# Vector-engine wait guarding the shared product buffers in the pipelined correlation and output stages

A Trainium2 kernel in raw Bass, reviewed for correctness before it was run.

## The reference

~~~python
import numpy as np
import jax
import jax.numpy as jnp
def _softmax(x, axis=-1):
    return jax.nn.softmax(x, axis=axis)
def _gelu(x):
    return jax.nn.gelu(x, approximate=True)
def _silu(x):
    return jax.nn.silu(x)
def _sigmoid(x):
    return jax.nn.sigmoid(x)
def _layernorm(x, axis=-1, eps=1e-05):
    m = jnp.mean(x, axis=axis, keepdims=True)
    v = jnp.var(x, axis=axis, keepdims=True)
    return (x - m) / jnp.sqrt(v + eps)
def _scatter_add(tgt, idx, src, axis=0):
    return tgt.at[idx].add(src)
def _segment_sum(src, seg, n):
    return jax.ops.segment_sum(src, seg, n)
kernel_name = 'mk_xattn_ffn_d1_seqx_r2_6a9774'
def setup_inputs(seed: int=0):
    np.random.seed(seed)
    _w = jnp.asarray
    def _rec_inputs():
        import jax
        import jax.numpy as jnp
        _rk = jax.random.key(seed)
        x = -0.000125 + 0.9999 * jax.random.normal(jax.random.fold_in(_rk, 1), (8, 512, 2048), jnp.float32)
        _lenS = 512 - jax.random.randint(jax.random.fold_in(_rk, 7), (8,), 0, max(1, 512 // 4) + 1, jnp.int32)
        _lenS2 = 512 - jax.random.randint(jax.random.fold_in(_rk, 8), (8,), 0, max(1, 512 // 4) + 1, jnp.int32)
        _ctx_4096P = jax.random.normal(jax.random.fold_in(_rk, 11), (8, 16, 2048), jnp.float32)
        _ctx_4096c = jax.random.dirichlet(jax.random.fold_in(_rk, 511), 0.3 * jnp.ones((16,), jnp.float32), (8, 512))
        _ctx_4096t = jnp.einsum('bsk,bkd->bsd', _ctx_4096c, _ctx_4096P)
        _ctx_4096t = _ctx_4096t * jax.lax.rsqrt(jnp.mean(jnp.square(_ctx_4096t)) + 1e-12) * 0.953939
        ctx_4096 = -1.52775e-05 + 0.999936 * (_ctx_4096t + 0.3 * jax.random.normal(jax.random.fold_in(_rk, 611), (8, 512, 2048), jnp.float32))
        return (x, ctx_4096)
    x, ctx_4096 = _rec_inputs()
    def _L0_xattn_setup():
        import jax, jax.numpy as jnp
        import numpy as np
        H = 8
        C = 2
        def _autocorrelation(Q, K, V):
            B, L, D = Q.shape
            d = D // H
            q = Q.reshape(B, L, H, d).transpose(0, 2, 1, 3)
            k = K.reshape(B, L, H, d).transpose(0, 2, 1, 3)
            v = V.reshape(B, L, H, d).transpose(0, 2, 1, 3)
            qf = jnp.fft.fft(q, axis=2)
            kf = jnp.fft.fft(k, axis=2)
            corr = jnp.fft.ifft(qf * jnp.conj(kf), axis=2).real
            topk = int(C * np.log(L))
            w, idx = jax.lax.top_k(corr.transpose(0, 1, 3, 2), topk)
            w = jax.nn.softmax(w, axis=-1)
            pos = jnp.arange(L)[:, None]
            out = jnp.zeros_like(v)
            for i in range(topk):
                g = jnp.minimum(idx[:, :, None, :, i] + pos, L - 1)
                out = out + w[:, :, None, :, i] * jnp.take_along_axis(v, g, axis=2)
            return out.transpose(0, 2, 1, 3).reshape(B, L, D)
        key = jax.random.key(seed)
        k1, k2, k3 = jax.random.split(key, 3)
        B, L, D = (16, 256, 2048)
        Q = jax.random.normal(k1, (B, L, D), dtype=jnp.float32)
        K = jax.random.normal(k2, (B, L, D), dtype=jnp.float32)
        V = jax.random.normal(k3, (B, L, D), dtype=jnp.float32)
        return {'Q': Q, 'K': K, 'V': V}
    _L0_xattn_all = _L0_xattn_setup()
    _L0_xattn_in = {k: v for k, v in _L0_xattn_all.items() if k in ()}
    del _L0_xattn_all
    def _L0_ffn_setup():
        import jax, jax.numpy as jnp
        import numpy as np
        B, T, D_IN, D_OUT = (8, 1024, 2048, 2048)
        N_LORAS, RANK = (16, 32)
        SCALING = 1.0
        key = jax.random.key(seed)
        ks = jax.random.split(key, 8)
        std = 1.0 / D_IN ** 0.5
        x = jax.random.normal(ks[0], (B, T, D_IN), dtype=jnp.float32)
        idx = jax.random.randint(ks[1], (B,), 0, N_LORAS)
        gate = jax.nn.one_hot(idx, N_LORAS, dtype=jnp.float32)
        kernel = jax.random.normal(ks[2], (D_IN, D_OUT), dtype=jnp.float32) * std
        bias = jnp.zeros((D_OUT,), dtype=jnp.float32)
        lora_A = jax.random.normal(ks[3], (N_LORAS, RANK, D_IN), dtype=jnp.float32) * std
        lora_B = jax.random.normal(ks[4], (N_LORAS, D_OUT, RANK), dtype=jnp.float32) * 0.01
        lora_A_shared = jax.random.normal(ks[5], (RANK, D_IN), dtype=jnp.float32) * std
        lora_B_shared = jax.random.normal(ks[6], (D_OUT, RANK), dtype=jnp.float32) * 0.01
        return {'x': x, 'gate': gate, 'kernel': kernel, 'bias': bias, 'lora_A': lora_A, 'lora_B': lora_B, 'lora_A_shared': lora_A_shared, 'lora_B_shared': lora_B_shared}
    _L0_ffn_all = _L0_ffn_setup()
    _L0_ffn_in = {k: v for k, v in _L0_ffn_all.items() if k in ('gate', 'kernel', 'bias', 'lora_A', 'lora_B', 'lora_A_shared', 'lora_B_shared')}
    del _L0_ffn_all
    return {'x': x, 'ctx_4096': ctx_4096, 'L0_ffn_gate': _L0_ffn_in['gate'], 'L0_ffn_kernel': _L0_ffn_in['kernel'], 'L0_ffn_bias': _L0_ffn_in['bias'], 'L0_ffn_lora_A': _L0_ffn_in['lora_A'], 'L0_ffn_lora_B': _L0_ffn_in['lora_B'], 'L0_ffn_lora_A_shared': _L0_ffn_in['lora_A_shared'], 'L0_ffn_lora_B_shared': _L0_ffn_in['lora_B_shared']}
def reference(x, ctx_4096, L0_ffn_gate, L0_ffn_kernel, L0_ffn_bias, L0_ffn_lora_A, L0_ffn_lora_B, L0_ffn_lora_A_shared, L0_ffn_lora_B_shared):
    import jax
    import jax.numpy as jnp
    def _L0_xattn_ref(Q, K, V):
        import jax, jax.numpy as jnp
        import numpy as np
        H = 8
        C = 2
        def _autocorrelation(Q, K, V):
            B, L, D = Q.shape
            d = D // H
            q = Q.reshape(B, L, H, d).transpose(0, 2, 1, 3)
            k = K.reshape(B, L, H, d).transpose(0, 2, 1, 3)
            v = V.reshape(B, L, H, d).transpose(0, 2, 1, 3)
            qf = jnp.fft.fft(q, axis=2)
            kf = jnp.fft.fft(k, axis=2)
            corr = jnp.fft.ifft(qf * jnp.conj(kf), axis=2).real
            topk = int(C * np.log(L))
            w, idx = jax.lax.top_k(corr.transpose(0, 1, 3, 2), topk)
            w = jax.nn.softmax(w, axis=-1)
            pos = jnp.arange(L)[:, None]
            out = jnp.zeros_like(v)
            for i in range(topk):
                g = jnp.minimum(idx[:, :, None, :, i] + pos, L - 1)
                out = out + w[:, :, None, :, i] * jnp.take_along_axis(v, g, axis=2)
            return out.transpose(0, 2, 1, 3).reshape(B, L, D)
        return _autocorrelation(Q, K, V)
    def _L0_ffn_ref(x, gate, kernel, bias, lora_A, lora_B, lora_A_shared, lora_B_shared):
        import jax, jax.numpy as jnp
        import numpy as np
        B, T, D_IN, D_OUT = (8, 1024, 2048, 2048)
        N_LORAS, RANK = (16, 32)
        SCALING = 1.0
        base_out = jnp.matmul(x, kernel) + bias
        b = gate.shape[0]
        x_flat = x.reshape(b, -1, x.shape[-1])
        A_eff = jnp.einsum('bn,nri->bri', gate, lora_A)
        B_eff = jnp.einsum('bn,nor->bor', gate, lora_B)
        Ax = jnp.einsum('bri,bti->btr', A_eff, x_flat)
        delta_flat = jnp.einsum('bor,btr->bto', B_eff, Ax)
        Ax_s = jnp.einsum('ri,bti->btr', lora_A_shared, x_flat)
        delta_flat = delta_flat + jnp.einsum('or,btr->bto', lora_B_shared, Ax_s)
        delta = delta_flat.reshape(x.shape[:-1] + (kernel.shape[-1],))
        return base_out + (SCALING * delta).astype(base_out.dtype)
    x = x + _L0_xattn_ref(_layernorm(x, axis=-1), ctx_4096, ctx_4096)
    x = x + _L0_ffn_ref(_layernorm(x, axis=-1), L0_ffn_gate, L0_ffn_kernel, L0_ffn_bias, L0_ffn_lora_A, L0_ffn_lora_B, L0_ffn_lora_A_shared, L0_ffn_lora_B_shared)
    return x
_drawn_inputs = setup_inputs
def setup_inputs(seed=0):
    import zlib
    import numpy as np
    out = dict(_drawn_inputs(seed))
    spreads = {'L0_ffn_bias': (0.0, 0.1)}
    factors = {}
    for name, (base, spread) in spreads.items():
        noise = np.random.default_rng([zlib.crc32(name.encode()), seed]).standard_normal(out[name].shape)
        drawn = base * np.exp(spread * noise) if base else spread * noise
        out[name] = jnp.asarray(drawn.astype(out[name].dtype))
    for name, factor in factors.items():
        out[name] = (out[name] * factor).astype(out[name].dtype)
    return out
~~~

## The kernel before

This version deadlocked:

~~~text
DeadlockException: Deadlock detected!
simulate(): machine quiescent with 53 timeline(s) still parked — deadlock:
  core 0 I-1105: parked on SemWait { wait: SyncWait { sync_type: semaphore, id: 150, ant_name: Some("cprod"), wait_mode: sem_ge_imm, wait_value: Some(8), wait_reg: None }, receive_overhead_ns: 35 }
  core 0 I-1106: parked on DeviceAcquire { device: Engine { engine: Pool, component: WAIT_STAGE }, role: OTHER, parts: DeviceParts { mask: 65535, mode: 0 } }
  core 0 I-1108: parked on DeviceAcquire { device: Engine { engine: Pool, component: WAIT_STAGE }, role: OTHER, parts: DeviceParts { mask: 65535, mode: 0 } }
  core 0 I-1110: parked on DeviceAcquire { device: Engine { engine: Pool, component: WAIT_STAGE }, role: OTHER, parts: DeviceParts { mask: 65535, mode: 0 } }
  core 0 I-1112: parked on DeviceAcquire { device: Engine { engine: Pool, component: WAIT_STAGE }, role: OTHER, parts: DeviceParts { mask: 65535, mode: 0 } }
  core 0 I-1114: parked on DeviceAcquire { device: Engine { engine: Pool, component: WAIT_STAGE }, role: OTHER, parts: DeviceParts { mask: 65535, mode: 0 } }
  core 0 I-1116: parked on DeviceAcquire { device: Engine { engine: Pool, component: WAIT_STAGE }, role: OTHER, parts: DeviceParts { mask: 65535, mode: 0 } }
  core 0 I-1117: parked on DeviceAcquire { device: Engine { engine: Pool, component: WAIT_STAGE }, role: OTHER, parts: DeviceParts { mask: 65535, mode: 0 } }
[cut]
~~~

Parts that the change does not touch are left out, as marked.

~~~python
from contextlib import ExitStack
import concourse.bass as bass
import numpy as np
from concourse import mybir
FP32 = mybir.dt.float32
FP16 = mybir.dt.float16
F32R = mybir.dt.float32r
U32 = mybir.dt.uint32
ALU = mybir.AluOpType
ACT = mybir.ActivationFunctionType
AXX = mybir.AxisListType.X
P = 128
B, L, D = 8, 512, 2048
TT = L // P
GC = 512
GPB = D // GC
NG = B * GPB
CT = GC // P
HALF = L // 2
TOPK = int(2 * np.log(L))
NT = B * TT
KT = D // P
NL, RANK = 16, 32
NLT = NL * RANK // P
EPS = 1e-5
NEG = float(np.float32(-3.0e38))
WSCALE = 2.0 ** 14
TSCALE = 2.0 ** 10
QSCALE = 2.0 ** 9
HSCALE = 1024.0
AXSCALE = 2.0 ** -21
ER, EI, OR, OI = range(4)
TURN = (2, 3, 0, 1)
assert TT == 4 and GPB == 4 and CT == 4 and 8 < TOPK <= 16
def dft_tables():
    n = np.arange(HALF)[:, None].astype(np.float64)
# ... lines 37 to 60 left out
def later(b, i):
    return not (isinstance(b, int) and b == 0 and i == 0)
def build(nc, x, ctx, gateT, w, bias, lora_a, lora_bT, lora_as, lora_bsT, fwd_tab, inv_tab, eye, rank_sel, nyq_mask, fwd_pair, out):
    x2 = nc.dram_tensor("x2_scratch", [B, L, D + 1024], FP32).ap()[:, :, 0:D]
    beff = nc.dram_tensor("beff_scratch", [B * RANK, D], FP32).ap()
    w_pair = nc.dram_tensor("w_pair_scratch", [2, KT, P, D + 1024], FP16).ap()[:, :, :, 0:D]
    aeff = nc.dram_tensor("aeff_scratch", [B + 1, P, KT * RANK], FP32).ap()
# ... lines 68 to 73 left out
    with ExitStack() as outer:
        def sb(name, shape, dt=FP32, where=outer):
            return where.enter_context(nc.sbuf_tensor(name, shape, dt))
        def sem(name, where=outer):
            return where.enter_context(nc.semaphore(name))
# ... lines 79 to 89 left out
        ps = outer.enter_context(nc.psum_tensor("ps", [P, 8, 512], FP32))
# ... lines 91 to 273 left out
        with ExitStack() as st:
# ... lines 275 to 347 left out
            pair_sum = sem("pair_sum", st)
            op_sum = sem("op_sum", st)
            hi_sum = sem("hi_sum", st)
            out_spec = sem("out_spec", st)
# ... lines 352 to 366 left out
            with nc.Block() as block:
# ... lines 368 to 448 left out
                def _(pool):
# ... lines 450 to 482 left out
                    def out_sums(b, g):
# ... lines 484 to 486 left out
                        for h in range(2):
# ... lines 488 to 492 left out
                            pool.wait_ge(pair_sum, 4 * n + 2 * h + 1)
                            nc.gpsimd.tensor_tensor(op[:, 0, r, :], mr[:, 0, :], mr[:, 1, :], ALU.add).then_inc(op_sum, 1)
                            pool.wait_ge(pair_sum, 4 * n + 2 * h + 2)
                            nc.gpsimd.tensor_tensor(op[:, 0, i, :], mi[:, 0, :], mi[:, 1, :], ALU.subtract).then_inc(op_sum, 1)
                            if h == 0:
                                pool.wait_ge(oprod, 8 * n + 4)
                                nc.gpsimd.tensor_tensor(op[:, 1, r, :], mhr[:, 0, :], mhr[:, 1, :], ALU.add).then_inc(op_sum, 1)
                                nc.gpsimd.tensor_tensor(op[:, 1, i, :], mhi[:, 0, :], mhi[:, 1, :], ALU.subtract).then_inc(op_sum, 1)
                    def next_rows(b):
                        pool.wait_ge(ve_ok, b + 1)
# ... lines 503 to 506 left out
                    def step(b, g, more, lead, far, rows):
# ... lines 508 to 512 left out
                        out_sums(b, g)
                        if rows and g == GPB - 1:
                            next_rows(b)
                        if more:
# ... lines 517 to 544 left out
                def _(act):
                    def normalise(b, g):
                        k = g % 2
                        if g == 0 and later(b, g):
                            if not isinstance(b, int) or b > 1:
                                act.wait_ge(rsn_ok, 2 * b - 2)
# ... lines 551 to 611 left out
                    def divide_w(b, g):
                        m, bank = GPB * b + g, near(g)
                        act.wait_ge(rz_ok, m + 1)
                        for j in range(CT):
                            act.wait_ge(exp_ok, 4 * m + j + 1)
                            nc.scalar.activation(ps[:, bank + j, :], ps[:, bank + j, :], ACT.Copy, scale=rz[:, j:j + 1]).then_inc(w_scaled, 1)
                    def transposed_out(b, g):
                        n = GPB * b + g
                        if later(b, g):
                            act.wait_ge(w_spec, 8 * n)
                        for k in range(4):
                            act.wait_ge(wt_spec, 4 * n + k + 1)
                            nc.scalar.activation(wt[:, 0, k, :], ps[:, near(g) + k, :], ACT.Copy, scale=WSCALE).then_inc(wt_hi, 1)
                    def weights_high(b, g, h):
                        m = piece(b, g, h)
                        if not (isinstance(m, int) and m == 0):
                            act.wait_ge(s_wst, 32 * m)
                        act.wait_ge(s_wc, 16 * m + 16)
                        nc.scalar.activation(wch[:, :], wc[:, :], ACT.Copy, scale=w_scale[:, 0:1]).then_inc(wch_ok, 1)
                    def sum_of_weights(b, g):
                        n = GPB * b + g
                        act.wait_ge(s_wx, 16 * n + 16)
                        nc.scalar.activation(xrow[:, :], xrow[:, :], ACT.Abs, accum_out=wsum[:, bass.ds(n, 1)]).then_inc(wx_used, 1)
                    def step(b, g, more, lead, far, convert):
                        n = GPB * b + g
                        transposed_out(b, g)
                        if convert:
                            weights_high(b, g, 0)
                        if more:
                            high_of_q(*ahead(b, g, 2))
                        if lead:
                            turn_row(*ahead(b, g, 1))
                            corr_to_sbuf(*ahead(b, g, 1))
                        if more:
                            store_c(*ahead(b, g, 2), True)
                        if convert:
                            weights_high(b, g, 1)
                        else:
                            sum_of_weights(b, g)
                        if far:
                            normalise(*ahead(b, g, 3))
                        if lead:
                            exponentials(*ahead(b, g, 1), more)
                            sums_of_top(*ahead(b, g, 1))
                            divide_w(*ahead(b, g, 1))
                        if far:
                            high_of_u(*ahead(b, g, 3))
                    act.wait_ge(s_tabs, 64)
                    nc.scalar.activation(fth[:, :, :, :], ft[:, :, :, :], ACT.Copy).then_inc(tab_hi, 1)
                    normalise(0, 0)
                    high_of_u(0, 0)
                    high_of_q(0, 0)
                    normalise(0, 1)
                    store_c(0, 0, False)
                    high_of_u(0, 1)
                    high_of_q(0, 1)
                    turn_row(0, 0)
                    corr_to_sbuf(0, 0)
                    store_c(0, 1, False)
                    normalise(0, 2)
                    exponentials(0, 0, True)
                    sums_of_top(0, 0)
                    divide_w(0, 0)
                    high_of_u(0, 2)
                    for g in range(GPB):
                        step(0, g, True, True, True, False)
                    with act.Fori(1, B // 2) as b:
                        for g in range(GPB):
                            step(b, g, True, True, True, False)
                    act.wait_ge(scale_ok, 1)
                    for g in range(GPB):
                        step(B // 2, g, True, True, True, True)
                    with act.Fori(B // 2 + 1, B - 1) as b:
                        for g in range(GPB):
                            step(b, g, True, True, True, True)
                    for g in range(GPB):
                        step(B - 1, g, g + 2 < GPB, g + 1 < GPB, g + 3 < GPB, True)
                @block.tensor
                def _(pe):
                    def forward_u(bank, kind, k, part):
                        for r in range(2):
                            row = 2 * part + r
                            for i, (tab, val) in enumerate(((fth, uh[:, row, :]), (ftl, uh[:, row, :]), (fth, cgl[:, k, row, :]))):
                                last = nc.tensor.matmul(ps[:, bank, :], tab[:, r, kind, :], val, start=(r == 0 and i == 0), stop=(r == 1 and i == 2))
                        return last
                    def forward_pair(bank, kind, pair, part):
                        for k in range(2):
                            for i, (tab, val) in enumerate(((0, 0), (1, 0), (0, 1))):
                                last = nc.tensor.matmul(ps[:, bank, :], fp[:, tab, k, kind, :], pair[val][:, 2 * part + k, :],
                                                        start=(k == 0 and i == 0), stop=(k == 1 and i == 2))
                        return last
                    def c_spectrum(b, g):
                        m, k = GPB * b + g, g % 2
                        pe.wait_ge(u_lo, 2 * m + 1)
                        for i in range(4):
                            if later(b, g):
                                pe.wait_ge(corr_out, 4 * m - 3 + i)
                            forward_u(near(g) + i, i, k, 1).then_inc(c_spec, 1)
                    def a_spectrum(b, g):
                        m, k = GPB * b + g, g % 2
                        pe.wait_ge(u_lo, 2 * m + 2)
                        if later(b, g) and later(b, g - 1):
                            pe.wait_ge(oprod, 8 * m - 8)
                        elif later(b, g):
                            pe.wait_ge(cprod, 4)
                        for i in range(4):
                            forward_u(far_side(g) + i, i, k, 0).then_inc(a_spec, 1)
                    def q_spectrum(b, g):
                        m, k = GPB * b + g, g % 2
                        pe.wait_ge(q_lo, 2 * m + 2)
                        if not (later(b, g) and later(b, g - 1)):
                            pe.wait_ge(c_out, 4 * m + 4)
                        for i in range(4):
                            if later(b, g) and later(b, g - 1):
                                pe.wait_ge(out_add, 4 * m - 7 + i)
                            forward_pair(near(g) + i, i, (qh, ql[k]), i // 2).then_inc(q_spec, 1)
                    def transpose_w(b, g):
                        n = GPB * b + g
                        pe.wait_ge(w_ready, 4 * n + 4)
                        for k in range(4):
                            for j in range(CT):
                                last = nc.tensor.transpose(ps[:, near(g) + k, j * P:(j + 1) * P], wd[:, j, k * P:(k + 1) * P], ident[:, :])
                            last.then_inc(wt_spec, 1)
                    def weight_spectra(b, g, lead):
                        n = GPB * b + g
                        pe.wait_ge(wt_lo, 4 * n + 4)
                        for i in range(4):
                            forward_pair(near(g) + i, (ER, EI)[i % 2], (wt[:, 0], wt[:, 1]), i // 2).then_inc(w_spec, 1)
                        if lead:
                            pe.wait_ge(cprod, 4 * n + 8)
                        for i in range(4):
                            forward_pair(far_side(g) + i, (OR, OI)[i % 2], (wt[:, 0], wt[:, 1]), i // 2).then_inc(w_spec, 1)
                    def correlation(b, g):
                        m = GPB * b + g
                        pe.wait_ge(cp_turn, m + 1)
                        if later(b, g):
                            pe.wait_ge(oprod, 8 * m - 4)
                        else:
                            pe.wait_ge(v_add, 4)
                        for j in range(CT):
                            for h in range(2):
                                for i in range(2):
                                    s = 2 * h + i
                                    last = nc.tensor.matmul(ps[:, far_side(g) + j, h * HALF:(h + 1) * HALF], cp[:, s, j * P:(j + 1) * P],
                                                            it[:, s, :], start=(i == 0), stop=(i == 1))
                            last.then_inc(corr_spec, 1)
                    def output(b, g, more):
                        n = GPB * b + g
                        pe.wait_ge(hi_sum, 2 * n + 2)
                        for t in TURN:
                            if more:
                                pe.wait_ge(c_out, 4 * n + 8 + (1, 3, 4, 4)[TURN[t]])
                            pe.wait_ge(op_sum, 6 * n + (4 if t > 1 else 6))
                            for s in range(4):
                                last = nc.tensor.matmul(ps[:, near(g) + TURN[t], :], it[:, s, (t % 2) * P:(t % 2 + 1) * P], op[:, t // 2, s, :],
                                                        start=(s == 0), stop=(s == 3))
                            last.then_inc(out_spec, 1)
                    def step(b, g, more, lead):
                        transpose_w(b, g)
                        if lead:
                            q_spectrum(*ahead(b, g, 1))
                        weight_spectra(b, g, lead)
                        if lead:
                            correlation(*ahead(b, g, 1))
                        if more:
                            c_spectrum(*ahead(b, g, 2))
                            a_spectrum(*ahead(b, g, 2))
                        output(b, g, more)
                    pe.wait_ge(s_tabs, 64)
                    pe.wait_ge(tab_hi, 1)
                    pe.wait_ge(tab_lo, 1)
                    c_spectrum(0, 0)
                    a_spectrum(0, 0)
                    q_spectrum(0, 0)
                    correlation(0, 0)
                    c_spectrum(0, 1)
                    a_spectrum(0, 1)
                    for g in range(GPB):
                        step(0, g, True, True)
                    with pe.Fori(1, B - 1) as b:
                        for g in range(GPB):
                            step(b, g, True, True)
                    for g in range(GPB):
                        step(B - 1, g, g + 2 < GPB, g + 1 < GPB)
                @block.vector
                def _(dve):
                    def mix_v(b, g):
                        m, k, bank = GPB * b + g, g % 2, far_side(g)
                        dve.wait_ge(c_out, 4 * m + 4)
                        dve.wait_ge(a_spec, 4 * m + 4)
                        nc.vector.tensor_tensor(spe[:, k, 0, 0::2, :], ps[:, bank + ER, :].unsqueeze(1).broadcast_to([P, 2, GC]),
                                                spe[:, k, 1, 0::2, :], ALU.add).then_inc(v_add, 1)
                        nc.vector.scalar_tensor_tensor(out=spe[:, k, 0, 1, :], in0=ps[:, bank + EI, :], scalar=nyq[:, 0:1],
                                                       in1=spe[:, k, 1, 1, :], op0=ALU.mult, op1=ALU.add).then_inc(v_add, 1)
                        nc.vector.tensor_tensor(spo[:, k, 0, :, :], ps[:, bank + OR:bank + OI + 1, :], spo[:, k, 1, :, :],
                                                ALU.subtract).then_inc(v_add, 1)
                        dve.wait_ge(v_add, 4 * m + 1)
                        nc.vector.tensor_tensor(spe[0:1, k, 0, 2, :], ps[0:1, bank + EI, :], spe[0:1, k, 1, 2, :], ALU.add).then_inc(v_add, 1)
                    def corr_products(b, g):
                        m, k, bank = GPB * b + g, g % 2, near(g)
                        if later(b, g):
                            dve.wait_ge(op_sum, 6 * m)
                        dve.wait_ge(v_add, 4 * m + 4)
                        dve.wait_ge(q_spec, 4 * m + 2)
                        nc.vector.tensor_tensor(mr[:, 0:2, :], ps[:, bank:bank + 2, :], spe[:, k, 0, 0:2, :], ALU.mult).then_inc(cprod, 1)
                        nc.vector.tensor_tensor(mi[:, 0:2, :], ps[:, bank:bank + 2, :], spe[:, k, 0, 1:3, :], ALU.mult).then_inc(cprod, 1)
                        dve.wait_ge(q_spec, 4 * m + 4)
                        nc.vector.tensor_tensor(mr[:, 2:4, :], ps[:, bank + 2:bank + 4, :], spo[:, k, 0, :, :], ALU.mult).then_inc(cprod, 1)
                        nc.vector.tensor_tensor(mi[:, 2:4, :], ps[:, bank + 2:bank + 4, :], spo[:, k, 0, ::-1, :], ALU.mult).then_inc(cprod, 1)
                    def weights_rest(b, g, h):
                        dve.wait_ge(wch_ok, piece(b, g, h) + 1)
                        nc.vector.scalar_tensor_tensor(out=wcl, in0=wc[:, :], scalar=w_scale[:, 0:1], in1=wch[:, :],
                                                       op0=ALU.mult, op1=ALU.subtract).then_inc(wcl_ok, 1)
                    def weight_scales():
                        dve.sem_clear(own)
                        dve.wait_ge(wx_used, KT)
                        nc.vector.tensor_reduce(wtop[:, 0:1], wsum[:, :], AXX, ALU.max).then_inc(top_ok, 1)
                        dve.wait_ge(topall_ok, 1)
                        nc.vector.tensor_scalar(wtop[:, 1:2], wtop[:, 1:2], 1e-30, None, ALU.max).then_inc(own, 1)
                        dve.wait_ge(own, 1)
                        nc.vector.tensor_scalar(wtop[:, 2:3].bitcast(U32), wtop[:, 1:2].bitcast(U32), 0x7F800000, None, ALU.bitwise_and).then_inc(own, 1)
                        dve.wait_ge(own, 2)
                        nc.vector.reciprocal(wtop[:, 3:4], wtop[:, 2:3]).then_inc(own, 1)
                        nc.vector.tensor_scalar(w_back[:, :], wtop[:, 2:3], 1.0 / (16384.0 * HSCALE), None, ALU.mult)
                        dve.wait_ge(own, 3)
                        nc.vector.tensor_scalar(w_scale[:, :], wtop[:, 3:4], 16384.0, None, ALU.mult).then_inc(scale_ok, 1)
                    def row_statistics(b, g):
                        n = GPB * b + g
                        dve.sem_clear(own)
                        dve.wait_ge(s_xrow, 16 * n + 16)
                        for c in range(4):
                            nc.vector.bn_stats(bn1[:, 6 * c:6 * c + 6], xrow[:, c * 512:(c + 1) * 512]).then_inc(own, 1)
                        dve.wait_ge(own, 4)
                        nc.vector.bn_aggr(mv1[:, g, :], bn1[:, :]).then_inc(row_used, 1)
                        if g == GPB - 1:
                            dve.wait_ge(row_used, n + 1)
                            if later(b, 0):
                                dve.wait_ge(rsn_ok, 2 * b)
                            nc.vector.tensor_scalar(nm1[:, :], mv1[:, :, 0], -1.0, None, ALU.mult)
                            nc.vector.tensor_scalar(ve1[:, :], mv1[:, :, 1], EPS, QSCALE ** -2, ALU.add, ALU.mult).then_inc(ve_ok, 1)
                    def w_rest(b, g):
                        n = GPB * b + g
                        if later(b, g):
                            dve.wait_ge(w_spec, 8 * n)
                        for k in range(4):
                            dve.wait_ge(wt_hi, 4 * n + k + 1)
                            nc.vector.scalar_tensor_tensor(out=wt[:, 1, k, :], in0=ps[:, near(g) + k, :], scalar=WSCALE, in1=wt[:, 0, k, :],
                                                           op0=ALU.mult, op1=ALU.subtract).then_inc(wt_lo, 1)
                    def out_products(b, g, lead):
                        n, k = GPB * b + g, g % 2
                        dve.wait_ge(c_out, 4 * n + 4)
                        split = "p (a r) c -> p a r c"
                        for h in range(2):
                            if h == 0:
                                dve.wait_ge(cp_sum, 2 * n + (4 if lead else 2))
                            else:
                                dve.wait_ge(op_sum, 6 * n + 1)
                            dve.wait_ge(w_spec, 8 * n + 4 * h + 4)
                            bank = far_side(g) if h else near(g)
                            wl, wlh = ps[:, bank:bank + 2, :], ps[:, bank:bank + 4, :].rearrange(split, a=2)
                            if h == 0:
                                v_r, v_i, z_r, z_i = spe[:, k, :, 0:2, :], spe[:, k, :, 1:3, :], spe[:, k, 1, 0:2, :], spe[:, k, 1, 1:3, :]
                            else:
                                v_r, v_i, z_r, z_i = spo[:, k, :, :, :], spo[:, k, :, ::-1, :], spo[:, k, 1, :, :], spo[:, k, 1, ::-1, :]
                            nc.vector.tensor_tensor(mr[:, :, :].rearrange(split, a=2), wlh, v_r, ALU.mult).then_inc(oprod, 1)
                            if h == 1:
                                dve.wait_ge(op_sum, 6 * n + 2)
                            nc.vector.tensor_tensor(mi[:, :, :].rearrange(split, a=2), wlh, v_i, ALU.mult).then_inc(oprod, 1)
                            if h == 1:
                                dve.wait_ge(op_sum, 6 * n + 4)
                            nc.vector.tensor_tensor(mhr[:, :, :], wl, z_r, ALU.mult).then_inc(oprod, 1)
                            nc.vector.tensor_tensor(mhi[:, :, :], wl, z_i, ALU.mult).then_inc(oprod, 1)
                        dve.wait_ge(oprod, 8 * n + 7)
                        nc.vector.tensor_tensor(op[:, 1, OR, :], mhr[:, 0, :], mhr[:, 1, :], ALU.add).then_inc(hi_sum, 1)
                        dve.wait_ge(oprod, 8 * n + 8)
                        nc.vector.tensor_tensor(op[:, 1, OI, :], mhi[:, 0, :], mhi[:, 1, :], ALU.subtract).then_inc(hi_sum, 1)
                    def top_lags(b, g, nxt):
                        m = GPB * b + g
                        dve.sem_clear(own)
                        dve.wait_ge(corr_out, 4 * m + 4)
                        nc.vector.tensor_tensor(cr[:, :, 0:HALF], eo[:, :, 0:HALF], eo[:, :, HALF:L], ALU.add).then_inc(own, 1)
                        nc.vector.tensor_tensor(cr[:, :, HALF:L], eo[:, :, 0:HALF], eo[:, :, HALF:L], ALU.subtract).then_inc(own, 1)
                        dve.wait_ge(own, 2)
                        for j in range(CT):
                            nc.vector.max(m16[:, j, 0:8], cr[:, j, :]).then_inc(own, 1)
                        for j in range(CT):
                            dve.wait_ge(own, 6 if j == 0 else j + 3)
                            nc.vector.match_replace(eo[:, j, :], m16[:, j, 0:8], cr[:, j, :], NEG).then_inc(max_ok if j == 0 else own, 1)
                        if nxt:
                            mix_v(*nxt)
                        for i, j in enumerate((1, 2, 3, 0)):
                            dve.wait_ge(own, min(7 + i, 9))
                            nc.vector.max(m16[:, j, 8:16], eo[:, j, :]).then_inc(own, 1)
                        dve.wait_ge(own, 13)
                        nc.vector.memset(m16[:, :, TOPK:16], NEG).then_inc(own, 1)
                        dve.wait_ge(own, 14)
                        for j in range(CT):
                            nc.vector.match_replace(eo[:, j, :], m16[:, j, 8:16], eo[:, j, :], NEG).then_inc(top12_ok if j == 0 else own, 1)
                        dve.wait_ge(z_ok, 4 * m + 4)
                        if later(b, g):
                            dve.wait_ge(wt_spec, 4 * m)
                        nc.vector.reciprocal(rz[:, :], zsum[:, :]).then_inc(rz_ok, 1)
                        for j in range(CT):
                            dve.wait_ge(own, max(15, 14 + j))
                            dve.wait_ge(w_scaled, 4 * m + j + 1)
                            nc.vector.scalar_tensor_tensor(out=wd[:, j, :], in0=eo[:, j, :], scalar=NEG, in1=ps[:, near(g) + j, :],
                                                           op0=ALU.is_le, op1=ALU.mult).then_inc(w_ready, 1)
                    def add_output(b, g):
                        n = GPB * b + g
                        dve.wait_ge(s_xr, 16 * n + 16)
                        for i, t in enumerate(TURN):
                            dve.wait_ge(out_spec, 4 * n + i + 1)
                            nc.vector.scalar_tensor_tensor(out=xv[:, t, :], in0=ps[:, near(g) + i, :], scalar=1.0 / (WSCALE * TSCALE),
                                                           in1=xv[:, t, :], op0=ALU.mult, op1=ALU.add).then_inc(out_add, 1)
                    def step(b, g, more, lead, rows, convert):
                        w_rest(b, g)
                        if lead:
                            corr_products(*ahead(b, g, 1))
                        if rows:
                            row_statistics(b, g)
                        if convert:
                            weights_rest(b, g, 0)
                        out_products(b, g, lead)
                        if lead:
                            top_lags(*ahead(b, g, 1), ahead(b, g, 2) if more else None)
                        add_output(b, g)
                        if convert:
                            weights_rest(b, g, 1)
                    dve.wait_ge(tab_hi, 1)
                    nc.vector.tensor_tensor(ftl[:, :, :, :], ft[:, :, :, :], fth[:, :, :, :], ALU.subtract).then_inc(tab_lo, 1)
                    mix_v(0, 0)
                    corr_products(0, 0)
                    top_lags(0, 0, (0, 1))
                    for g in range(GPB):
                        step(0, g, True, True, True, False)
                    with dve.Fori(1, B // 2) as b:
                        for g in range(GPB):
                            step(b, g, True, True, True, False)
                    weight_scales()
                    with dve.Fori(B // 2, B - 2) as b:
                        for g in range(GPB):
                            step(b, g, True, True, True, True)
                    for g in range(GPB):
                        step(B - 2, g, True, True, False, True)
                    for g in range(GPB):
                        step(B - 1, g, g + 2 < GPB, g + 1 < GPB, False, True)
        mid.close()
        with ExitStack() as st:
            w_hi = sb("w_hi", [P, KT, D], FP16, st)
            w_lo = sb("w_lo", [P, KT, D], FP16, st)
            a_f = sb("a_f", [P, 2, KT, RANK], FP32, st)
            a_hi = sb("a_hi", [P, KT, 2, RANK], FP16, st)
            a_lo = sb("a_lo", [P, KT, 2, RANK], FP16, st)
            xt = sb("xt", [P, 2, D], FP32, st)
            h = sb("h", [P, D], FP32, st)
            h_hi = sb("h_hi", [P, 2, KT, P], FP16, st)
            h_lo = sb("h_lo", [P, 2, KT, P], FP16, st)
            b_f = sb("b_f", [4 * RANK, D], FP32, st)
            b_hi = sb("b_hi", [4 * RANK, D], FP16, st)
            b_lo = sb("b_lo", [2 * RANK, D], FP16, st)
            brow = sb("brow", [P, D], FP32, st)
            vl = sb("vl", [P, D], FP32, st)
            bn2 = sb("bn2", [P, 4, 6], FP32, st)
            mv2 = sb("mv2", [P, 2], FP32, st)
            ve2 = sb("ve2", [P, 1], FP32, st)
            rp2 = sb("rp2", [P, 1], FP32, st)
            rs2 = sb("rs2", [P, 1], FP32, st)
            nb2 = sb("nb2", [P, 1], FP32, st)
            ax = sb("ax", [P, 2, 2 * RANK], FP32, st)
            axT = sb("axT", [4 * RANK, P], FP16, st)
            s_row = sem("s_row", st)
            s_brow = sem("s_brow", st)
            s_vl = sem("s_vl", st)
            vl_ok = sem("vl_ok", st)
            s_ab = sem("s_ab", st)
            ab_hi = sem("ab_hi", st)
            ab_lo = sem("ab_lo", st)
            s_w = [sem(f"s_w{k}", st) for k in range(8)]
            s_xt = [sem(f"s_xt{k}", st) for k in range(2)]
            s_out = [sem(f"s_out{k}", st) for k in range(2)]
            own2 = sem("own2", st)
            ve_ok = sem("ve_ok", st)
            rp_ok = sem("rp_ok", st)
            nb_ok = sem("nb_ok", st)
            h_ok = sem("h_ok", st)
            bias_ok = sem("bias_ok", st)
            ht_spec = sem("ht_spec", st)
            hi_ok = sem("hi_ok", st)
            lo_ok = sem("lo_ok", st)
            ax_spec = sem("ax_spec", st)
            ax_ok = sem("ax_ok", st)
            axt_spec = sem("axt_spec", st)
            axt_hi = sem("axt_hi", st)
            axt_lo = sem("axt_lo", st)
            d_spec = sem("d_spec", st)
            d_ok = sem("d_ok", st)
            y_spec = sem("y_spec", st)
            y_ok = sem("y_ok", st)
            with nc.Block() as block:
                out_t = out.rearrange("b (t p) c -> b p t c", p=P)
                @block.sync
                def _(sp):
# ... lines 1014 to 1036 left out
                    def step(b, t, more):
# ... lines 1038 to 1040 left out
                        if more:
                            if t == 0 and not (isinstance(b, int) and b == B - 1):
                                sp.wait_ge(ab_lo, 2 * b + 2)
                                load_ab(b + 1)
                            sp.wait_ge(s_out[t % 2], 16 * (2 * b + t // 2 + 1))
                            load(*ahead(b, t, 2))
                            if t == TT - 2 and not (isinstance(b, int) and b == B - 1):
                                sp.wait_ge(vl_ok, TT * b + TT)
                                load_last(b + 1)
# ... lines 1050 to 1077 left out
                def _(act):
# ... lines 1079 to 1085 left out
                    def high_of_h(b, t):
                        n, k = TT * b + t, t % 2
                        if later(b, t) and later(b, t - 1):
                            act.wait_ge(y_spec, 4 * n - 4)
                        for q in range(4):
# ... lines 1091 to 1127 left out
                def _(pe):
# ... lines 1129 to 1151 left out
                    def chunk(b, t, c):
# ... lines 1153 to 1156 left out
                        for i in range(KT):
                            if not later(b, t) and i % (KT // 2) == 0:
                                pe.wait_ge(s_w[2 * c + i // (KT // 2)], 32)
                            nc.tensor.matmul(ps[:, c, :], h_hi[:, k, i, :], w_hi[:, i, cols], start=(i == 0), stop=False)
                            nc.tensor.matmul(ps[:, c, :], h_hi[:, k, i, :], w_lo[:, i, cols], start=False, stop=False)
                            last = nc.tensor.matmul(ps[:, c, :], h_lo[:, k, i, :], w_hi[:, i, cols], start=False, stop=(i == KT - 1))
                            if c == 0 and i == KT // 2:
                                pe.wait_ge(ax_ok, n + 1)
                                nc.tensor.transpose(ps[:, 5, 0:P], ax[:, :, :].rearrange("p s r -> p (s r)"), ident[:, :]).then_inc(axt_spec, 1)
# ... lines 1166 to 1196 left out
                def _(dve):
# ... lines 1198 to 1257 left out
                    def step(b, t, more):
# ... lines 1259 to 1264 left out
                        add_adapter(b, t)
                        if more and t == TT - 1:
                            rest_of_ab(b + 1)
                        finish(b, t, 1)
# ... lines 1269 to 1285 left out
def kernel(x, ctx_4096, L0_ffn_gate, L0_ffn_kernel, L0_ffn_bias, L0_ffn_lora_A, L0_ffn_lora_B,
# ... lines 1287 to 1292 left out
    arrays = {
# ... lines 1294 to 1305 left out
        "rank_sel": np.ascontiguousarray(np.tile(np.eye(RANK, dtype=np.float32), (P // RANK, 1))),
# ... lines 1307 to 1310 left out
    args = [nc.dram_tensor(name, a.shape, mybir.dt.from_np(a.dtype), kind="ExternalInput").ap() for name, a in arrays.items()]
    args.append(nc.dram_tensor("out", (B, L, D), FP32, kind="ExternalOutput").ap())
# ... lines 1313 to 1316 left out
~~~

## The change

Piece n+1's correlation products run on the Vector engine ahead of piece n's output products, and both stages use the same `mr` and `mi` buffers. The change sets the wait in `corr_products` to the sums the Pool engine finished for the previous piece, so that the current piece's sums, which come later in program order, are no longer demanded. The first two pieces need no such wait. This lets the Vector, Pool and Tensor engines move through the step without the circular wait that stopped the earlier version.

~~~diff
--- before.py
+++ after.py
@@ -808,10 +808,10 @@
                         dve.wait_ge(v_add, 4 * m + 1)
                         nc.vector.tensor_tensor(spe[0:1, k, 0, 2, :], ps[0:1, bank + EI, :], spe[0:1, k, 1, 2, :], ALU.add).then_inc(v_add, 1)
                     def corr_products(b, g):
                         m, k, bank = GPB * b + g, g % 2, near(g)
-                        if later(b, g):
-                            dve.wait_ge(op_sum, 6 * m)
+                        if later(b, g) and later(b, g - 1):
+                            dve.wait_ge(op_sum, 6 * m - 6)
                         dve.wait_ge(v_add, 4 * m + 4)
                         dve.wait_ge(q_spec, 4 * m + 2)
                         nc.vector.tensor_tensor(mr[:, 0:2, :], ps[:, bank:bank + 2, :], spe[:, k, 0, 0:2, :], ALU.mult).then_inc(cprod, 1)
                         nc.vector.tensor_tensor(mi[:, 0:2, :], ps[:, bank:bank + 2, :], spe[:, k, 0, 1:3, :], ALU.mult).then_inc(cprod, 1)
~~~

## The check

The check is the build for the chip, then a run in the instruction-level simulator with its race detector on. The run must end, and the outputs must be finite and agree with the reference within bounds. The ways it can end:

A. it passes
B. a data race: two accesses to the same memory (SBUF, PSUM or DRAM) that nothing orders, a PSUM bank conflict among them
C. a semaphore race: a wait that different increments can meet, or an increment or clear that is not ordered with a wait and can change what the wait sees
D. deadlock or hang: instructions wait on each other for ever, whether the build finds the cycle, the simulator stops, or the run times out
E. NaN or inf turns up in an output or on the way
F. wrong values: finite, but they differ from the reference by more than the check allows
G. a read of memory that was never written or still holds another tile's data, or an access out of bounds
H. the build refuses the kernel: no space, an operand or instruction that the hardware rules do not allow, or a check of the builder such as low-precision accumulation
I. the chip stops the program with an error

## The review, before the run

**The changed wait.** `step(b, g)` with n = 4b+g runs `corr_products` for m = n+1, then `out_products` for n. `out_sums` raises `op_sum` six times per piece: four at h = 0 and two at h = 1. The old target 6m = 6n+6 needed the sums of `out_products(n)`, which came later on the same engine. The new target 6m−6 = 6n asks only for pieces 0 to n−1. For m = 1 the value would be 0, so skipping the wait is harmless. The Fori values agree with the unrolled ones.

**mr and mi.**
- Pool's last reads of piece n−1 are its op_sum 6n−1 and 6n. The wait covers them. `add_output(n-1)` already implied them through `out_spec`, because `output` waits for `op_sum`.
- Pool's reads of `corr_products(n+1)` finish before `out_products(n)` through `cp_sum >= 2n+4`. With no lead, 2·31+2 = 64 is the right total.
- The h = 1 overwrites wait for op_sum 6n+1, 6n+2 and 6n+4, matching the Pool order. Safe.

**Deadlock, walked for n = 0.**
- `q_spectrum(0,1)` needs c_out 8, and `mix_v(0,1)` ran inside `top_lags(0,0)`.
- cprod reaches 8, which releases Pool (the parked `cprod >= 8`) and the odd half of `weight_spectra`.
- h = 0 products lead to oprod 4, `correlation(0,1)`, `corr_out`, `c_spectrum(0,2)`. h = 1 leads to oprod 8 and `a_spectrum(0,2)`.
- `output` then has hi_sum 2, op_sum 6 and c_out 12. No cycle appears in the visible code.

**PSUM in the steady state.** The waits show that `far_side(n+1)` equals `near(n)`.
- `correlation(n+1)` writes `near(n)` after oprod 8n+4.
- ACT copies it out in `corr_to_sbuf`, counted by `corr_out`.
- `c_spectrum(n+2)` reuses those banks only after `corr_out` 4n+5+i.
- `output(n)` writes the same banks after c_out 4n+8+(1,3,4,4), so it follows the ACT copies. Safe while `more` holds.
- `q_spectrum` waits per bank for `out_add`. The odd weight spectra wait for cprod 4n+8.

**PSUM in the tail: least trust.** The last calls are `step(B - 1, g, g + 2 < GPB, g + 1 < GPB)`. At g = 2, n = 30, `more` is False and `lead` is True.
- PE runs `correlation(7,3)` into `far_side(3)`, then skips `c_spectrum` and `a_spectrum`, then runs `output(7,2,False)` into `near(2)`. These are the same four banks.
- The `c_out` wait sits under `if more:`. The remaining waits are `hi_sum >= 62` and `op_sum >= 184` or 186.
- `hi_sum` comes from `out_products(30)`. Before it, the Vector engine has waited for c_out 124, cp_sum 64, w_spec, op_sum, wt_hi and wch_ok.
- The wch_ok increment comes from `weights_high(b, g, 0)`, which ACT issues before `corr_to_sbuf(7,3)`.
- The Vector engine waits for `corr_out` 128 only in `top_lags(7,3)`, after `hi_sum`.
- Pool's visible waits before `op_sum` are `pair_sum` and `oprod`.

Nothing shown therefore orders the ACT reads of correlation 31 before the PE writes of output 30. In time, ACT probably finishes during the h = 1 products. That is luck, and an ordering check does not accept it. The Trainium skill's PSUM page calls for semaphores per bank and quadrant between a TensorE write and another engine's read.

A guard such as `pe.wait_ge(corr_out, 4 * n + 8)` for lead without more would close it. The only escape is a `corr_out` wait in the hidden Pool lines ahead of the `op_sum` increments, which is unlikely.

**Other tail reuse.**
- `weight_spectra(31)` overwrites `near(30)` after wt_lo 128, which follows `add_output(30)` in Vector order. Safe.
- `exponentials(31)` follows `max_ok`, after `out_products(30)`. Safe.

**Numerics and build.** No arithmetic, shape or allocation changes. The hidden code leaves some risk of a further stall or of wrong values.

A 24%, B 59%, C 3%, D 7%, E 1%, F 4%, G 1%, H 1%, I 0%.

Forecast: B.

## The result

The version failed with a data race.

~~~text
PsumBankConflict: PSUM bank conflict (core 0): PE WRITE(ps) and the earlier Activation READ(ps) both use PSUM bank 0, partitions 0-31, and nothing orders them: the earlier instruction is Activation instruction #1152 and engine PE is only synchronized with Activation instructions through #1151. Two engines may not access one 2048-byte PSUM bank within the same 32-partition quadrant at the same time, reads included and whether or not their bytes overlap (here partitions 0-127 on Activation and 0-127 on PE): the bank is one single-ported RAM per partition and the hardware does not arbitrate. On trn2 the NEFF runs to completion and NRT reports TRAINIUM_NC_ERROR_TYPE_PSUM_COLLISION (NRT_EXEC_COMPLETED_WITH_ERR, code 1004), a colliding read can return corrupted data and a colliding Activation or DVE write is mostly dropped; measured for every pairing of a PE write, an Activation read or write and a DVE read or write in one block, clean across quadrants and across banks. Order the two with a semaphore wait, or put them on different banks. (neuron-cc's scheduler fences such pairs, in a pass concourse does not run; Tile serializes the accesses to each PSUM bank.)
Prior Instruction I-4037 : ACT Activation wait:S[corr_spec]>=125 out=[dt.float32@eo_set:[[2048, 128], [1, 512]]] in=[dt.float32@ps_set:[[4096, 128], [1, 512]], 0, 1, 0] func=ActivationFunctionType.Copy  update:S[corr_out]++1
Current Instruction I-6503 :  PE Matmult wait:S[op_sum]>=184 out=[dt.float32@ps_set:[[4096, 128], [1, 512]]] in=[dt.float32@op_set+2048:[[4096, 128], [1, 512]], dt.float32@it_set:[[1024, 128], [1, 128]]] start_tensor_calc=True stop_tensor_calc=False tile_size=(128, 128) tile_position=(0, 0) 
~~~

## The repair

A later version passed the same check. Against the failing version:

~~~diff
--- before.py
+++ after.py
@@ -749,40 +749,42 @@
                         else:
                             pe.wait_ge(v_add, 4)
                         for j in range(CT):
                             for h in range(2):
                                 for i in range(2):
                                     s = 2 * h + i
                                     last = nc.tensor.matmul(ps[:, far_side(g) + j, h * HALF:(h + 1) * HALF], cp[:, s, j * P:(j + 1) * P],
                                                             it[:, s, :], start=(i == 0), stop=(i == 1))
                             last.then_inc(corr_spec, 1)
-                    def output(b, g, more):
+                    def output(b, g, more, lead):
                         n = GPB * b + g
                         pe.wait_ge(hi_sum, 2 * n + 2)
+                        if lead and not more:
+                            pe.wait_ge(corr_out, 4 * n + 8)
                         for t in TURN:
                             if more:
                                 pe.wait_ge(c_out, 4 * n + 8 + (1, 3, 4, 4)[TURN[t]])
                             pe.wait_ge(op_sum, 6 * n + (4 if t > 1 else 6))
                             for s in range(4):
                                 last = nc.tensor.matmul(ps[:, near(g) + TURN[t], :], it[:, s, (t % 2) * P:(t % 2 + 1) * P], op[:, t // 2, s, :],
                                                         start=(s == 0), stop=(s == 3))
                             last.then_inc(out_spec, 1)
                     def step(b, g, more, lead):
                         transpose_w(b, g)
                         if lead:
                             q_spectrum(*ahead(b, g, 1))
                         weight_spectra(b, g, lead)
                         if lead:
                             correlation(*ahead(b, g, 1))
                         if more:
                             c_spectrum(*ahead(b, g, 2))
                             a_spectrum(*ahead(b, g, 2))
-                        output(b, g, more)
+                        output(b, g, more, lead)
                     pe.wait_ge(s_tabs, 64)
                     pe.wait_ge(tab_hi, 1)
                     pe.wait_ge(tab_lo, 1)
                     c_spectrum(0, 0)
                     a_spectrum(0, 0)
                     q_spectrum(0, 0)
                     correlation(0, 0)
                     c_spectrum(0, 1)
                     a_spectrum(0, 1)
~~~

## Why

**What the change did.** The earlier version stopped in the first trips. `corr_products(0, 1)` stands ahead of `out_products(0, 0)` in `step(0, 0, ...)` on Vector, and it waited for `op_sum` 6. Those six increments come from Pool's `out_sums(0, 0)`, which needs products made by `out_products(0, 0)`. Pool was parked on `cprod` 8, and the fourth product of `corr_products(0, 1)` is the increment that makes 8. The new target `6 * m - 6` asks only for earlier pieces. The run now goes on to piece 30, so that cycle is gone. The failure is an older gap in `output`, a function the change does not touch.

**The two instructions.**
- The prior one is the ACT copy that waits for `corr_spec` 125 and increments `corr_out`. Since 125 = 4·31 + 1, it is the first copy of `corr_to_sbuf(7, 3)`. It reads bank 0.
- The current one is the PE matmul that waits for `op_sum` 184. Since 184 = 6·30 + 4, it belongs to `output(7, 2, False)`. The operand at `op_set+2048` is `op[:, 1, 0, :]`, and the one at `it_set` without an offset is `it[:, 0, 0:128]`, so t = 2, s = 0 and the bank is `near(2) + TURN[2]`, which is `near(2) + 0`. The message puts that at bank 0 as well.

**Why nothing orders them.** PE writes correlation 31 into those banks, and ACT must copy it out before PE reuses them. While `more` is true, PE waits for that copy itself: `c_spectrum(n+2)` has `pe.wait_ge(corr_out, 4 * m - 3 + i)`, which comes to 4n+5 up to 4n+8. `output` also waits for `c_out`.

In `step(B - 1, g, g + 2 < GPB, g + 1 < GPB)`, g = 2 gives `more` False and `lead` True. PE issues `correlation(7, 3)`, skips `c_spectrum`, and skips the `c_out` waits under `if more:`. In `output`, only the waits for `hi_sum` 62 and `op_sum` 184 or 186 remain.

Vector issues `out_products(7, 2)`, the source of `hi_sum`, before `top_lags(7, 3)`, where it waits for `corr_out` 128. So `hi_sum` does not carry the copies through that wait. The message shows that neither `hi_sum` nor `op_sum` carries them by another path: PE is synchronised with ACT only through #1151, and the read is #1152.

That limit fits `pe.wait_ge(cp_turn, m + 1)` in `correlation`, since ACT calls `turn_row` just before `corr_to_sbuf`. The body of `turn_row` is left out, so this is a reading.

**The repair.** The deciding lines are `if lead and not more:` and `pe.wait_ge(corr_out, 4 * n + 8)`. For n = 30 the value is 128 = 4·32, which is the last copy of piece 31. All four banks have then been read before the first matmul of `output`.

The condition holds only at g = 2 of the last batch. The `lead` term matters because at n = 31 the value would be 132, while 32 pieces give only 128 increments. The passing run shows that the wait adds no cycle; ACT's copies wait on `corr_spec`, which PE raises earlier.

The changed signature and call only pass the flag. Nothing else in the repair differs, so the passing run also clears the new `op_sum` target. The wait is a true order between the reads and the overwrite, so it cures the fault.

**Not settled.** The evidence does not show whether the two accesses would have overlapped in time.

## On a chip

The order is missing in the program itself, so harm is possible on a chip: the Trainium skill's PSUM page says that a TensorE write meeting a ScalarE read in one bank and quadrant raises `PSUM_COLLISION`, ends with status 1004 and can return wrong data to the reader. If it came first, the matmul would also overwrite correlation values that ACT has not yet copied. Whether the timing on a chip would bring them together was not run; the Vector and Pool work in between may let ACT finish first.

## The review in hindsight

The review was right in the letter and in the place. The deciding step was to follow the flags into the last batch: "At g = 2, n = 30, `more` is False and `lead` is True." It then saw that `c_spectrum` and the `c_out` wait both vanish while `correlation(7,3)` still runs. Tracing `hi_sum` back showed that Vector waits for `corr_out` 128 only later, in `top_lags(7,3)`. The guard it proposed, `pe.wait_ge(corr_out, 4 * n + 8)`, is the one in the repair.

One thing it left unsaid: the skipped `c_spectrum` takes with it the `corr_out` wait, which the review had named as a guard of the steady state. It also followed Vector's `wch_ok` as the link to ACT and passed over PE's own `cp_turn` wait in `correlation`, which stands closer to the copies if `turn_row` is what raises it. Neither changes the conclusion.

## What to carry to other kernels

When a software pipeline drops a stage in its tail, list the waits that stage carried and ask which later writes relied on them. Here the skipped `c_spectrum` held the only PE wait on `corr_out`, the count of ACT's copies of the correlation out of four banks. Also check the flag pair that occurs in a single trip, and make sure that a wait added there can still be met in the trip after it. When a change removes a deadlock, review the code that the stopped run had not reached, since older gaps there may come to light once a run gets that far.
